# A change to a kernel

A Trainium2 kernel in raw Bass. Each change is traced through the code before it is run; then its result is given, and at the end why.

## The inputs

From the reference program:

~~~python
kernel_name = 'mk_rec_standalone_d1_rec_r8_23d28b'
_drawn_inputs = setup_inputs
def setup_inputs(seed: int=0):
    np.random.seed(seed)
    _w = jnp.asarray
    def _rec_inputs():
        import jax
        import jax.numpy as jnp
        _rk = jax.random.key(seed)
        r_inputs = -0.000611745 + 1.00059 * jax.random.normal(jax.random.fold_in(_rk, 1), (2048, 39, 16), jnp.float32)
        return r_inputs
    r_inputs = _rec_inputs()
    def _L0_rec_setup():
        import jax, jax.numpy as jnp
        import numpy as np
        B, M, K = (512, 39, 16)
        CIN_LAYERS = [128, 128, 128]
        key = jax.random.key(seed)
        ks = jax.random.split(key, 8)
        inputs = jax.random.normal(ks[0], (B, M, K), jnp.float32)
        params = {}
        h = M
        for i, f in enumerate(CIN_LAYERS):
            params[f'W{i}'] = jax.random.normal(ks[1 + 2 * i], (h * M, f), jnp.float32) * 0.05
            params[f'b{i}'] = jnp.zeros((f,), jnp.float32)
            h = f // 2
        out_size = sum((f // 2 for f in CIN_LAYERS))
        params['W_lin'] = jax.random.normal(ks[7], (out_size, 1), jnp.float32) * 0.05
        return {'inputs': inputs, **params}
    _L0_rec_all = _L0_rec_setup()
    _L0_rec_in = {k: v for k, v in _L0_rec_all.items() if k in ('W0', 'b0', 'W1', 'b1', 'W2', 'b2', 'W_lin')}
    del _L0_rec_all
    return {'r_inputs': r_inputs, 'L0_rec_W0': _L0_rec_in['W0'], 'L0_rec_b0': _L0_rec_in['b0'], 'L0_rec_W1': _L0_rec_in['W1'], 'L0_rec_b1': _L0_rec_in['b1'], 'L0_rec_W2': _L0_rec_in['W2'], 'L0_rec_b2': _L0_rec_in['b2'], 'L0_rec_W_lin': _L0_rec_in['W_lin']}
def setup_inputs(seed=0):
    import zlib
    import numpy as np
    out = dict(_drawn_inputs(seed))
    spreads = {'L0_rec_b0': (0.0, 0.1), 'L0_rec_b1': (0.0, 0.1), 'L0_rec_b2': (0.0, 0.458)}
    factors = {}
    for name, (base, spread) in spreads.items():
        noise = np.random.default_rng([zlib.crc32(name.encode()), seed]).standard_normal(out[name].shape)
        drawn = base * np.exp(spread * noise) if base else spread * noise
        out[name] = jnp.asarray(drawn.astype(out[name].dtype))
    for name, factor in factors.items():
        out[name] = (out[name] * factor).astype(out[name].dtype)
    return out
~~~

## The kernel

This version passes the check below.

~~~python
from contextlib import ExitStack
import concourse.bass as bass
from concourse import mybir
F32 = mybir.dt.float32
ALU = mybir.AluOpType
ACT = mybir.ActivationFunctionType
P = 128
QUAD = 32
BANK = 512
def cin_kernel(nc, x, w0, w0_mirror, w1, w2, b0, b1, b2, w_lin, out, dims):
    BATCH, M, K, F = dims
    HALF = F // 2
    NBLK = x.shape[0]
    NB = x.shape[2]
    BB = NB // K
    D = (M + 1) // 2
    DPC = P // M
    C0 = (D - 2) // DPC
    IC = M - QUAD
    ROWS0 = [DPC * M + (IC if c < 2 else 0) for c in range(C0)]
    QPT = P // QUAD
    T = M // QPT
    T2, T1 = T, T + 1
    CHUNKS = [(0, t) for t in range(T)] + [(0, T2)] + [(1, t) for t in range(T)] + [(0, T1)]
    CH = len(CHUNKS)
    X0_GROUPS = [(0, 1), (1, 2), (2, 4), (4, C0)]
    XB_GROUPS = [(0, 1), (1, 3), (3, 5), (5, T)]
    NH = NB // BANK
    RING = 10
    U = 2
    assert NH == 2 and 2 * CH % RING == 0 and NBLK % U == 0 and HALF == 2 * QUAD and M == QPT * T + 3
    assert D == DPC * C0 + 2 and DPC * M + IC <= P
    STEPS = NBLK // U
    ROT_LOADS = [DPC + 1, DPC + 1, DPC, DPC]
    BC_LOADS = [QPT] * len(XB_GROUPS) + [3]
    SMALL = 7
    TAIL = RING + 1
    LAST = NBLK - 1
    assert BATCH == P // QUAD * BANK
    with ExitStack() as ctx:
        def sb(name, shape):
            return ctx.enter_context(nc.sbuf_tensor(name, shape, F32))
        def ps(name, shape):
            return ctx.enter_context(nc.psum_tensor(name, shape, F32))
        def sem(name):
            return ctx.enter_context(nc.semaphore(name))
        w0_sb = sb("w0_sb", [P, C0 + 1, F])
        w1_sb = sb("w1_sb", [P, CH, F])
        w2_sb = sb("w2_sb", [P, CH, HALF])
        bias = sb("bias", [P, 3])
        wl_col = sb("wl_col", [P, 2])
        ones = sb("ones", [P, QUAD])
        x_rep = sb("x_rep", [P, NB])
        x_rot = sb("x_rot", [P, C0, NB])
        x_seed = sb("x_seed", [P, NB])
        x_rep_s = sb("x_rep_s", [P, BANK])
        x_rot_s = sb("x_rot_s", [P, BANK])
        x_bc = sb("x_bc", [P, U, T + 2, NB])
        prev = [[sb(f"prev{l}{a}", [P, NB]) for a in range(2)] for l in (1, 2)]
        prod = sb("prod", [P, RING, NB])
        w0m_sb = prod[:, RING - 1, 0:(C0 + 1) * F].rearrange("p (c f) -> p c f", f=F)
        res01 = sb("res01", [P, NB])
        res2 = sb("res2", [P, BANK])
        sum01 = sb("sum01", [P, BB])
        sum2 = sb("sum2", [P, BB])
        pool01 = sb("pool01", [P, BATCH])
        pool2 = sb("pool2", [P, BB + BATCH])
        y_sb = x_seed[:, 0:BANK]
        acc0 = ps("acc0", [P, NH, BANK])
        acc1 = ps("acc1", [P, NH, BANK])
        acc2 = ps("acc2", [P, BANK])
        acc_y = ps("acc_y", [P, BANK])
        w0_loaded = sem("w0_loaded")
        w0_cleared = sem("w0_cleared")
        w0_ready = sem("w0_ready")
        w1_loaded = sem("w1_loaded")
        w2_loaded = sem("w2_loaded")
        small_loaded = sem("small_loaded")
        ones_ready = sem("ones_ready")
        split_loaded = sem("split_loaded")
        rep_loaded = sem("rep_loaded")
        seed_cleared = sem("seed_cleared")
        seed_loaded = sem("seed_loaded")
        seed_spread = sem("seed_spread")
        rot_loaded = [sem(f"rot_loaded{g}") for g in range(len(X0_GROUPS))]
        bc_loaded = [[sem(f"bc_loaded{u}{g}") for g in range(len(XB_GROUPS) + 1)]
                     for u in range(U)]
        prod0_ready = sem("prod0_ready")
        prod_ready = sem("prod_ready")
        chunk_used = sem("chunk_used")
        acc0_full = sem("acc0_full")
        prev_ready = [sem(f"prev{l}_ready") for l in (1, 2)]
        res01_ready = sem("res01_ready")
        res2_ready = sem("res2_ready")
        res2_cleared = sem("res2_cleared")
        sum01_ready = sem("sum01_ready")
        sum2_ready = sem("sum2_ready")
        pooled = sem("pooled")
        y_ready = sem("y_ready")
        y_copied = sem("y_copied")
        y_stored = sem("y_stored")
        block = ctx.enter_context(nc.Block())
        @block.sync
        def _(sp):
            def rows_of(i, first, ap, col=0):
                base = x[i, first:first + 1, col:NB]
                return bass.AP(tensor=base.tensor, offset=base.offset, ap=ap)
            def load_pairs(i):
                for h in range(NH):
                    rows = slice(HALF * h, HALF * h + HALF)
                    src = rows_of(i, IC, [[NB, QUAD], [0, 2], [1, BANK]], BANK * h)
                    sp.dma_start(x_rep_s[rows, :], src).then_inc(split_loaded, 16)
                    src = rows_of(i, IC + D - 2, [[NB, QUAD], [NB, 2], [1, BANK]], BANK * h)
                    sp.dma_start(x_rot_s[rows, :], src).then_inc(split_loaded, 16)
                for r, n in ((0, 48), (48, 48), (96, ROWS0[0] - 96)):
                    sp.dma_start(x_rep[r:r + n, :], x[i, r % M:r % M + n, :]).then_inc(rep_loaded, 16)
                for g, (c0, c1) in enumerate(X0_GROUPS):
                    for d in range(DPC):
                        src = rows_of(i, DPC * c0 + d, [[NB, M], [DPC * NB, c1 - c0], [1, NB]])
                        sp.dma_start(x_rot[M * d:M * d + M, c0:c1, :], src).then_inc(rot_loaded[g], 16)
                    if g < 2:
                        src = x[i, D - 2 + g:D - 2 + g + IC, :]
                        sp.dma_start(x_rot[DPC * M:DPC * M + IC, g, :], src).then_inc(rot_loaded[g], 16)
            def load_bc(i, u):
                for g, (t0, t1) in enumerate(XB_GROUPS):
                    for q in range(QPT):
                        src = rows_of(i, QPT * t0 + q, [[0, QUAD], [QPT * NB, t1 - t0], [1, NB]])
                        sp.dma_start(x_bc[QUAD * q:QUAD * q + QUAD, u, t0:t1, :], src).then_inc(bc_loaded[u][g], 16)
                for q in range(2):
                    src = rows_of(i, QPT * T + q, [[0, HALF], [1, NB]])
                    sp.dma_start(x_bc[HALF * q:HALF * q + HALF, u, T2, :], src).then_inc(bc_loaded[u][-1], 16)
                src = rows_of(i, M - 1, [[0, P], [1, NB]])
                sp.dma_start(x_bc[:, u, T1, :], src).then_inc(bc_loaded[u][-1], 16)
            load_pairs(0)
            sp.dma_start(w1_sb[:], w1).then_inc(w1_loaded, 16)
            sp.dma_start(w2_sb[:], w2).then_inc(w2_loaded, 16)
            sp.wait_ge(acc0_full, 1)
            load_pairs(1)
            load_bc(1, 1)
            for i in range(U):
                sp.wait_ge(acc0_full, i + 2)
                load_pairs(i + 2)
                sp.wait_ge(prod_ready, i * (2 * CH) + 2 * CH)
                load_bc(i + 2, i)
            with sp.Fori(1, STEPS - 1) as j:
                for u in range(U):
                    i = j * U + u
                    sp.wait_ge(acc0_full, i + 2)
                    load_pairs(i + 2)
                    sp.wait_ge(prod_ready, i * (2 * CH) + 2 * CH)
                    load_bc(i + 2, u)
            sp.wait_ge(y_copied, 1)
            y_rows = x_seed[0:P - QUAD + 1:QUAD, 0:BANK]
            sp.dma_start(out, y_rows).then_inc(y_stored, 16)
            sp.wait_ge(y_stored, 16)
        @block.vector
        def _(dve):
            def seed(t):
                rows = ((0, HALF, T), (HALF, P, T + 1)) if t == T2 else ((0, P, T + 2 if t == T1 else t),)
                for r0, r1, row in rows:
                    nc.vector.stream_shuffle(x_bc[r0:r1, 0, t, :], x_seed[r0:r1, :],
                                             [row] * QUAD).then_inc(seed_spread, 1)
            def products0(i, seeds=()):
                dve.wait_ge(split_loaded, i * (32 * NH) + 32 * NH)
                nc.vector.tensor_tensor(x_rot_s[:], x_rot_s[:], x_rep_s[:], ALU.mult).then_inc(prod0_ready, 1)
                dve.wait_ge(rep_loaded, i * (16 * 3) + 16 * 3)
                for g, (c0, c1) in enumerate(X0_GROUPS):
                    dve.wait_ge(rot_loaded[g], i * (16 * ROT_LOADS[g]) + 16 * ROT_LOADS[g])
                    for c in range(c0, c1):
                        r = x_rot[0:ROWS0[c], c, :]
                        nc.vector.tensor_tensor(r, r, x_rep[0:ROWS0[c], :], ALU.mult).then_inc(prod0_ready, 1)
                        for t in seeds[c:c + 1]:
                            seed(t)
            def product(layer, c, u, slot):
                a, t = CHUNKS[c]
                old, new = prev[layer - 1][a], x_bc[:, u, t, :]
                if t < T1:
                    mul = nc.vector.tensor_tensor(prod[:, slot, :], old[:], new, ALU.mult)
                elif layer == 2:
                    mul = nc.vector.tensor_tensor(prod[0:HALF, slot, :], old[0:HALF, :], new[0:HALF], ALU.mult)
                else:
                    for h in range(NH):
                        k, n = slice(HALF * h, HALF * h + HALF), slice(BANK * h, BANK * h + BANK)
                        mul = nc.vector.tensor_tensor(prod[k, slot, n], old[k, n], new[k, n], ALU.mult)
                mul.then_inc(prod_ready, 1)
            def products1_seeded():
                spread_by = {T2: T + 2, T1: T + 3}
                for c, (a, t) in enumerate(CHUNKS):
                    if a == 0 or t == T1:
                        dve.wait_ge(seed_spread, spread_by.get(t, t + 1))
                    if t == 0:
                        dve.wait_ge(prev_ready[0], a + 1)
                    dve.wait_ge(chunk_used, c + 1)
                    product(1, c, 0, c % RING)
                    if c in (4, 6, 8):
                        seed({4: T - 1, 6: T2, 8: T1}[c])
            def products1(i, u, loads, first, phase=0):
                group = {t0: g for g, (t0, _) in enumerate(XB_GROUPS)}
                group[T2] = len(XB_GROUPS)
                for c, (a, t) in enumerate(CHUNKS):
                    if a == 0 and t in group:
                        dve.wait_ge(bc_loaded[u][group[t]], loads * (16 * BC_LOADS[group[t]]))
                    if t == 0:
                        dve.wait_ge(prev_ready[0], i * 2 + a + 1)
                    dve.wait_ge(chunk_used, first + c + 1)
                    product(1, c, u, (phase + c) % RING)
            def products2(i, u, first, part=range(CH)):
                for c in part:
                    a, t = CHUNKS[c]
                    if t == 0:
                        dve.wait_ge(prev_ready[1], i * 2 + a + 1)
                    dve.wait_ge(chunk_used, first + c + 1)
                    product(2, c, u, c % RING)
                    if c == TAIL:
                        dve.wait_ge(res01_ready, i * 2 + 3)
                        channel_sum(sum01, res01).then_inc(sum01_ready, 1)
            def channel_sum(total, res):
                return nc.vector.tensor_reduce(total[:], res[:].rearrange("p (k b) -> p b k", b=BB),
                                               mybir.AxisListType.X, ALU.add)
            def channel_sum2(i):
                dve.wait_ge(res2_ready, i + 1)
                channel_sum(sum2, res2).then_inc(sum2_ready, 1)
            nc.vector.memset(ones[:], 1.0).then_inc(ones_ready, 1)
            nc.vector.memset(res2[:], 0.0).then_inc(res2_cleared, 1)
            dve.sem_inc(sum01_ready, 1)
            dve.wait_ge(w0_loaded, 32)
            nc.vector.memset(w0m_sb[0:M, 0, :], 0.0).then_inc(w0_cleared, 1)
            dve.wait_ge(w0_cleared, 1)
            nc.vector.tensor_tensor(w0_sb[:], w0_sb[:], w0m_sb, ALU.add).then_inc(w0_ready, 1)
            dve.wait_ge(seed_loaded, 16 * 2 * QPT)
            seed(0)
            seed(1)
            products0(0, range(2, 2 + C0))
            for i in range(U):
                if i == 0:
                    products1_seeded()
                else:
                    products1(i, i, 1, i * (2 * CH))
                channel_sum2(i)
                products0(i + 1)
                products2(i, i, i * (2 * CH) + CH)
            with dve.Fori(1, STEPS - 1) as j:
                for u in range(U):
                    i = j * U + u
                    products1(i, u, j + u, i * (2 * CH))
                    channel_sum2(i)
                    products0(i + 1)
                    products2(i, u, i * (2 * CH) + CH)
            n = (LAST - 1) * (2 * CH)
            products1(LAST - 1, 0, STEPS - 1, n)
            channel_sum2(LAST - 1)
            products0(LAST)
            products2(LAST - 1, 0, n + CH, range(TAIL))
            products1(LAST, 1, STEPS, n + CH + TAIL, TAIL)
            products2(LAST - 1, 0, n + 2 * CH, range(TAIL, CH))
            products2(LAST, 1, n + 3 * CH)
            channel_sum2(LAST)
            channel_sum2(NBLK)
            dve.wait_ge(y_ready, 1)
            nc.vector.tensor_copy(y_sb, acc_y[:]).then_inc(y_copied, 1)
        @block.gpsimd
        def _(pool):
            nc.gpsimd.memset(x_seed[:], 0.0).then_inc(seed_cleared, 1)
        @block.tensor
        def _(pe):
            def split(acc, w, rhs, start, stop):
                for h in range(NH):
                    k = slice(HALF * h, HALF * h + HALF)
                    mm = nc.tensor.matmul(acc[:, h, :], w[k, :], rhs[h], start=start, stop=stop)
                return mm
            def full(acc, w, rhs, start, stop):
                for h in range(NH):
                    mm = nc.tensor.matmul(acc[:, h, :], w, rhs[:, BANK * h:BANK * h + BANK], start=start, stop=stop)
                return mm
            def keep_warm(n):
                for _ in range(n):
                    nc.tensor.matmul(acc_y[:], res2[:, 0:P], res2[:], start=True, stop=True)
            def layer0(i, first=False):
                if not first:
                    pe.wait_ge(res01_ready, i * 2)
                pe.wait_ge(prod0_ready, i * (C0 + 1) + 1)
                split(acc0, w0_sb[:, C0, :], [x_rot_s[0:HALF, :], x_rot_s[HALF:P, :]], True, False)
                for c in range(C0):
                    pe.wait_ge(prod0_ready, i * (C0 + 1) + c + 2)
                    k = ROWS0[c]
                    mm = full(acc0, w0_sb[0:k, c, :], x_rot[0:k, c, :], False, c == C0 - 1)
                mm.then_inc(acc0_full, 1)
            def layer1(i, first, phase=0):
                pe.wait_ge(res01_ready, i * 2 + 1)
                for c in range(CH):
                    pe.wait_ge(prod_ready, first + c + 1)
                    s = (phase + c) % RING
                    if c < CH - 1:
                        mm = full(acc1, w1_sb[:, c, :], prod[:, s, :], c == 0, False)
                    else:
                        mm = split(acc1, w1_sb[:, c, :], [prod[0:HALF, s, 0:BANK], prod[HALF:P, s, BANK:NB]],
                                   False, True)
                    mm.then_inc(chunk_used, 1)
            def layer2(i, first, part=range(CH)):
                pe.wait_ge(w2_loaded, 16)
                pe.wait_ge(res2_ready, i + 1)
                for c in part:
                    if c < CH - 1:
                        pe.wait_ge(prod_ready, first + (c + 1 if c < CH - 2 else CH))
                    k = P if c < CH - 1 else HALF
                    for h in range(NH):
                        mm = nc.tensor.matmul(acc2[HALF * h:HALF * h + HALF, :], w2_sb[0:k, c, :],
                                              prod[0:k, c % RING, BANK * h:BANK * h + BANK],
                                              start=(c == 0), stop=(c == CH - 1))
                    mm.then_inc(chunk_used, 1)
            pe.sem_inc(chunk_used, RING)
            pe.wait_ge(res2_cleared, 1)
            keep_warm(5)
            pe.wait_ge(w0_ready, 1)
            layer0(0, first=True)
            keep_warm(4)
            pe.wait_ge(w1_loaded, 16)
            with pe.Fori(0, STEPS - 1) as j:
                for u in range(U):
                    i = j * U + u
                    layer1(i, i * (2 * CH))
                    layer0(i + 1)
                    layer2(i, i * (2 * CH) + CH)
            n = (LAST - 1) * (2 * CH)
            layer1(LAST - 1, n)
            layer0(LAST)
            layer2(LAST - 1, n + CH, range(TAIL))
            layer1(LAST, n + CH + TAIL, TAIL)
            layer2(LAST - 1, n + 2 * CH, range(TAIL, CH))
            layer2(LAST, n + 3 * CH)
            pe.wait_ge(ones_ready, 1)
            for g, (pool, skip) in enumerate(((pool01, 0), (pool2, BB))):
                pe.wait_ge(pooled, 2 * NBLK + g)
                for q in range(P // QUAD):
                    mm = nc.tensor.matmul(acc_y[QUAD * q:QUAD * q + QUAD, :], ones[:],
                                          pool[:, skip + BANK * q:skip + BANK * q + BANK],
                                          start=(g == 0), stop=(g == 1))
            mm.then_inc(y_ready, 1)
        @block.scalar
        def _(act):
            def spread(dst, acc, layer):
                src = acc[HALF:P, :, :].rearrange("p h n -> p (h n)")
                for g in range(2):
                    op = nc.scalar.activation(dst[0][HALF * g:HALF * g + HALF, :], src, ACT.Relu,
                                              bias=bias[HALF:P, layer:layer + 1])
                op.then_inc(prev_ready[layer], 1)
                for q in range(QPT):
                    h = HALF + QUAD * ((q + 1) % 2)
                    op = nc.scalar.activation(dst[1][QUAD * q:QUAD * q + QUAD, :],
                                              acc[h:h + QUAD, :, :].rearrange("p h n -> p (h n)"), ACT.Relu,
                                              bias=bias[h:h + QUAD, layer:layer + 1])
                op.then_inc(prev_ready[layer], 1)
            def keep01(acc, layer):
                nc.scalar.activation(res01[HALF * layer:HALF * layer + HALF, :],
                                     acc[0:HALF, :, :].rearrange("p h n -> p (h n)"), ACT.Relu,
                                     bias=bias[0:HALF, layer:layer + 1]).then_inc(res01_ready, 1)
            def evacuate0(i):
                act.wait_ge(acc0_full, i + 1)
                spread(prev[0], acc0, 0)
                act.wait_ge(sum01_ready, i + 1)
                keep01(acc0, 0)
            def evacuate1(i, used):
                act.wait_ge(chunk_used, used + RING)
                spread(prev[1], acc1, 1)
                keep01(acc1, 1)
            def evacuate2(i, used):
                act.wait_ge(chunk_used, used + RING)
                act.wait_ge(sum2_ready, i + 1)
                nc.scalar.activation(res2[:], acc2[:], ACT.Relu, bias=bias[:, 2:3]).then_inc(res2_ready, 1)
            def weigh(pool, column, total, g):
                act.wait_ge(small_loaded, 16 * SMALL)
                nc.scalar.activation(pool[:, bass.ds(column, BB)], total[:], ACT.Copy,
                                     scale=wl_col[:, g:g + 1]).then_inc(pooled, 1)
            def weigh01(i):
                act.wait_ge(sum01_ready, i + 2)
                weigh(pool01, i * BB, sum01, 0)
            def weigh2(i):
                act.wait_ge(sum2_ready, i + 1)
                weigh(pool2, i * BB, sum2, 1)
            act.dma_start(w0_sb[:], w0).then_inc(w0_loaded, 16)
            act.dma_start(w0m_sb, w0_mirror).then_inc(w0_loaded, 16)
            act.wait_ge(seed_cleared, 1)
            for q in range(QPT):
                base = x[0, q:q + 1, :]
                rows = bass.AP(tensor=base.tensor, offset=base.offset, ap=[[QPT * NB, T], [1, NB]])
                act.dma_start(x_seed[QUAD * q:QUAD * q + T, :], rows).then_inc(seed_loaded, 16)
                act.dma_start(x_seed[QUAD * q + T:QUAD * q + T + 3, :], x[0, QPT * T:M, :]).then_inc(seed_loaded, 16)
            act.dma_start(bias[:, 0:1], b0).then_inc(small_loaded, 16)
            act.dma_start(bias[:, 1:2], b1).then_inc(small_loaded, 16)
            for g in range(2):
                act.dma_start(bias[HALF * g:HALF * g + HALF, 2:3], b2[0:HALF, :]).then_inc(small_loaded, 16)
                act.dma_start(wl_col[HALF * g:HALF * g + HALF, 1:2],
                              w_lin[2 * HALF:3 * HALF, :]).then_inc(small_loaded, 16)
            act.dma_start(wl_col[:, 0:1], w_lin[0:2 * HALF, :]).then_inc(small_loaded, 16)
            act.sem_inc(res01_ready, 1)
            act.wait_ge(res2_cleared, 1)
            nc.scalar.activation(sum2[0:1, 0:1], res2[0:1, 0:1], ACT.Relu)
            act.sem_inc(res2_ready, 1)
            act.wait_ge(small_loaded, 16 * SMALL)
            evacuate0(0)
            with act.Fori(0, STEPS - 1) as j:
                for u in range(U):
                    i = j * U + u
                    weigh2(i)
                    evacuate1(i, i * (2 * CH) + CH)
                    evacuate0(i + 1)
                    weigh01(i)
                    evacuate2(i, i * (2 * CH) + 2 * CH)
            n = (LAST - 1) * (2 * CH)
            weigh2(LAST - 1)
            evacuate1(LAST - 1, n + CH)
            evacuate0(LAST)
            weigh01(LAST - 1)
            act.wait_ge(prod_ready, n + 3 * CH)
            evacuate1(LAST, n + 2 * CH + TAIL)
            evacuate2(LAST - 1, n + 3 * CH)
            weigh2(LAST)
            weigh01(LAST)
            evacuate2(LAST, n + 4 * CH)
            weigh2(NBLK)
def kernel(r_inputs, L0_rec_W0, L0_rec_b0, L0_rec_W1, L0_rec_b1, L0_rec_W2, L0_rec_b2, L0_rec_W_lin):
    import numpy as np
    import concourse.bacc as bacc
    from concourse.bass_utils import run_bass_kernel_spmd
    x, W0, W1, W2 = (np.asarray(a) for a in (r_inputs, L0_rec_W0, L0_rec_W1, L0_rec_W2))
    BATCH, M, K = x.shape
    F = W0.shape[1]
    H = F // 2
    BB = 1024 // K
    D = (M + 1) // 2
    xb = x.reshape(BATCH // BB, BB, M, K).transpose(0, 2, 3, 1).reshape(BATCH // BB, M, K * BB)
    xb = np.concatenate([xb, xb[:, 0:D - 1]], axis=1)
    C0, IC = 6, M - 32
    c, p = np.meshgrid(np.arange(C0), np.arange(128), indexing="ij")
    extra = (p >= 3 * M) & (c < 2) & (p < 3 * M + IC)
    d, i = np.where(extra, D - 2 + c, 3 * c + np.minimum(p // M, 2)), p % M
    split = np.arange(128) % 64
    d = np.concatenate([d, D - 2 + split[None] % 2]).T
    i = np.concatenate([i, IC + split[None] // 2]).T
    W0 = W0.reshape(M, M, F)
    w0, w0_mirror = W0[i, (i + d) % M], W0[(i + d) % M, i]
    T = M // 4
    chunks = [(0, t) for t in range(T + 1)] + [(1, t) for t in range(T)] + [(0, T + 1)]
    q, r = np.divmod(np.arange(128), 32)
    h = np.stack([32 * ((q + a) % 2) + r for a, _ in chunks], axis=1)
    m = np.stack([4 * t + q if t < T else 4 * T + q // 2 if t == T else 0 * q + M - 1 for _, t in chunks], axis=1)
    w1, w2 = W1[h * M + m], W2[h * M + m][:, :, 0:H]
    ins = {"x": xb, "w0": w0, "w0_mirror": w0_mirror, "w1": w1, "w2": w2,
           "b0": np.asarray(L0_rec_b0).reshape(F, 1), "b1": np.asarray(L0_rec_b1).reshape(F, 1),
           "b2": np.asarray(L0_rec_b2).reshape(F, 1), "w_lin": np.asarray(L0_rec_W_lin)}
    nc = bacc.Bacc("TRN2", target_bir_lowering=False, num_devices=1, dynamic_dma_scratch_size=1024)
    arrays, args = {}, []
    for name, v in ins.items():
        arrays[name] = np.ascontiguousarray(v)
        args.append(nc.dram_tensor(name, v.shape, mybir.dt.from_np(v.dtype), kind="ExternalInput").ap())
    args.append(nc.dram_tensor("out", (4, BATCH // 4), F32, kind="ExternalOutput").ap())
    cin_kernel(nc, *args, (BATCH, M, K, F))
    r = run_bass_kernel_spmd(nc, [arrays], core_ids=[0])
    return r.results[0]["out"].reshape(BATCH, 1)
~~~

## The check

Each version is built for the chip and then run in the instruction-level simulator with its race detector on. The run must end, and the outputs must be finite and agree with the reference within bounds. A version can fail by a data race, a semaphore race, a deadlock, NaN or inf, wrong values, a read of memory that it has not written, or a refusal by the build. The simulator fills memory that was never written with NaN and refuses most reads of bytes that still belong to an earlier tile. The race detector takes semaphore waits and drains, with what follows from them, as order. Queue order serves between TensorE's matmuls and transposes, except in the row-tile case below; on another engine it does not order a compute instruction's write after an earlier compute instruction's read, whatever the distance. It also counts as data races, when nothing orders them, two engines on one PSUM bank and 32-partition quadrant, reads included; two matmuls from different row tiles of one tiling mode into one bank and quadrant; and two Pool instructions in which different Q7 cores both read or both write the same 16 partitions, the cores being counted from each operand's start partition. A wait on an engine's compute instruction covers its earlier compute instructions. Most reads of SBUF or PSUM bytes last written under another tensor's name are refused, padding included.

## Change 1, to the kernel above

~~~diff
--- before.py
+++ after.py
@@ -23,6 +23,10 @@
     T2, T1 = T, T + 1
     CHUNKS = [(0, t) for t in range(T)] + [(0, T2)] + [(1, t) for t in range(T)] + [(0, T1)]
     CH = len(CHUNKS)
+    ORDER = [CH - 1] + list(range(CH - 1))
+    RUNS = [(0, 1), (1, 1), (2, 2), (4, 2), (6, 2), (8, 2), (10, 1), (11, 1), (12, 2), (14, 2), (16, 2), (18, 2)]
+    RUN_OF = [n for n, (_, w) in enumerate(RUNS) for _ in range(w)]
+    NR = len(RUNS)
     X0_GROUPS = [(0, 1), (1, 2), (2, 4), (4, C0)]
     XB_GROUPS = [(0, 1), (1, 3), (3, 5), (5, T)]
     NH = NB // BANK
@@ -32,9 +36,10 @@
     assert D == DPC * C0 + 2 and DPC * M + IC <= P
     STEPS = NBLK // U
     ROT_LOADS = [DPC + 1, DPC + 1, DPC, DPC]
-    BC_LOADS = [QPT] * len(XB_GROUPS) + [3]
+    BC_T1, BC_T2 = len(XB_GROUPS), len(XB_GROUPS) + 1
+    BC_LOADS = [QPT] * len(XB_GROUPS) + [1, 2]
     SMALL = 7
-    TAIL = RING + 1
+    TAIL_RUNS, TAIL = 8, 12
     LAST = NBLK - 1
     assert BATCH == P // QUAD * BANK
     with ExitStack() as ctx:
@@ -75,19 +80,22 @@
         w0_ready = sem("w0_ready")
         w1_loaded = sem("w1_loaded")
         w2_loaded = sem("w2_loaded")
+        w2_ready = sem("w2_ready")
         small_loaded = sem("small_loaded")
         ones_ready = sem("ones_ready")
         split_loaded = sem("split_loaded")
+        pairs_asked = sem("pairs_asked")
         rep_loaded = sem("rep_loaded")
         seed_cleared = sem("seed_cleared")
         seed_loaded = sem("seed_loaded")
         seed_spread = sem("seed_spread")
         rot_loaded = [sem(f"rot_loaded{g}") for g in range(len(X0_GROUPS))]
-        bc_loaded = [[sem(f"bc_loaded{u}{g}") for g in range(len(XB_GROUPS) + 1)]
+        bc_loaded = [[sem(f"bc_loaded{u}{g}") for g in range(len(XB_GROUPS) + 2)]
                      for u in range(U)]
         prod0_ready = sem("prod0_ready")
         prod_ready = sem("prod_ready")
         chunk_used = sem("chunk_used")
+        split_used = sem("split_used")
         acc0_full = sem("acc0_full")
         prev_ready = [sem(f"prev{l}_ready") for l in (1, 2)]
         res01_ready = sem("res01_ready")
@@ -105,13 +113,14 @@
             def rows_of(i, first, ap, col=0):
                 base = x[i, first:first + 1, col:NB]
                 return bass.AP(tensor=base.tensor, offset=base.offset, ap=ap)
-            def load_pairs(i):
+            def load_split(i):
                 for h in range(NH):
                     rows = slice(HALF * h, HALF * h + HALF)
                     src = rows_of(i, IC, [[NB, QUAD], [0, 2], [1, BANK]], BANK * h)
                     sp.dma_start(x_rep_s[rows, :], src).then_inc(split_loaded, 16)
                     src = rows_of(i, IC + D - 2, [[NB, QUAD], [NB, 2], [1, BANK]], BANK * h)
                     sp.dma_start(x_rot_s[rows, :], src).then_inc(split_loaded, 16)
+            def load_pairs(i):
                 for r, n in ((0, 48), (48, 48), (96, ROWS0[0] - 96)):
                     sp.dma_start(x_rep[r:r + n, :], x[i, r % M:r % M + n, :]).then_inc(rep_loaded, 16)
                 for g, (c0, c1) in enumerate(X0_GROUPS):
@@ -128,26 +137,39 @@
                         sp.dma_start(x_bc[QUAD * q:QUAD * q + QUAD, u, t0:t1, :], src).then_inc(bc_loaded[u][g], 16)
                 for q in range(2):
                     src = rows_of(i, QPT * T + q, [[0, HALF], [1, NB]])
-                    sp.dma_start(x_bc[HALF * q:HALF * q + HALF, u, T2, :], src).then_inc(bc_loaded[u][-1], 16)
+                    sp.dma_start(x_bc[HALF * q:HALF * q + HALF, u, T2, :], src).then_inc(bc_loaded[u][BC_T2], 16)
                 src = rows_of(i, M - 1, [[0, P], [1, NB]])
-                sp.dma_start(x_bc[:, u, T1, :], src).then_inc(bc_loaded[u][-1], 16)
+                sp.dma_start(x_bc[:, u, T1, :], src).then_inc(bc_loaded[u][BC_T1], 16)
+            load_split(0)
             load_pairs(0)
             sp.dma_start(w1_sb[:], w1).then_inc(w1_loaded, 16)
             sp.dma_start(w2_sb[:], w2).then_inc(w2_loaded, 16)
+            sp.wait_ge(split_used, 1)
+            load_split(1)
             sp.wait_ge(acc0_full, 1)
             load_pairs(1)
             load_bc(1, 1)
-            for i in range(U):
-                sp.wait_ge(acc0_full, i + 2)
-                load_pairs(i + 2)
-                sp.wait_ge(prod_ready, i * (2 * CH) + 2 * CH)
-                load_bc(i + 2, i)
+            sp.wait_ge(split_used, 2)
+            load_split(2)
+            sp.wait_ge(acc0_full, 2)
+            load_pairs(2)
+            sp.wait_ge(prod_ready, 2 * NR)
+            load_bc(2, 0)
+            sp.wait_ge(split_used, 3)
+            load_split(3)
+            sp.wait_ge(acc0_full, 3)
+            load_pairs(3)
+            sp.wait_ge(prod_ready, 4 * NR)
+            load_bc(3, 1)
             with sp.Fori(1, STEPS - 1) as j:
                 for u in range(U):
                     i = j * U + u
+                    sp.wait_ge(split_used, i + 2)
+                    load_split(i + 2)
                     sp.wait_ge(acc0_full, i + 2)
+                    sp.sem_inc(pairs_asked, 1)
                     load_pairs(i + 2)
-                    sp.wait_ge(prod_ready, i * (2 * CH) + 2 * CH)
+                    sp.wait_ge(prod_ready, i * (2 * NR) + 2 * NR)
                     load_bc(i + 2, u)
             sp.wait_ge(y_copied, 1)
             y_rows = x_seed[0:P - QUAD + 1:QUAD, 0:BANK]
@@ -160,58 +182,64 @@
                 for r0, r1, row in rows:
                     nc.vector.stream_shuffle(x_bc[r0:r1, 0, t, :], x_seed[r0:r1, :],
                                              [row] * QUAD).then_inc(seed_spread, 1)
-            def products0(i, seeds=()):
+            def product_split(i):
                 dve.wait_ge(split_loaded, i * (32 * NH) + 32 * NH)
                 nc.vector.tensor_tensor(x_rot_s[:], x_rot_s[:], x_rep_s[:], ALU.mult).then_inc(prod0_ready, 1)
+            def products0(i, seeds=()):
                 dve.wait_ge(rep_loaded, i * (16 * 3) + 16 * 3)
                 for g, (c0, c1) in enumerate(X0_GROUPS):
                     dve.wait_ge(rot_loaded[g], i * (16 * ROT_LOADS[g]) + 16 * ROT_LOADS[g])
                     for c in range(c0, c1):
                         r = x_rot[0:ROWS0[c], c, :]
                         nc.vector.tensor_tensor(r, r, x_rep[0:ROWS0[c], :], ALU.mult).then_inc(prod0_ready, 1)
-                        for t in seeds[c:c + 1]:
-                            seed(t)
-            def product(layer, c, u, slot):
-                a, t = CHUNKS[c]
+                        if c < len(seeds):
+                            seed(seeds[c])
+            def product(layer, n, u, phase=0):
+                pos, w = RUNS[n]
+                a, t = CHUNKS[ORDER[pos]]
+                s = (phase + pos) % RING
                 old, new = prev[layer - 1][a], x_bc[:, u, t, :]
-                if t < T1:
-                    mul = nc.vector.tensor_tensor(prod[:, slot, :], old[:], new, ALU.mult)
-                elif layer == 2:
-                    mul = nc.vector.tensor_tensor(prod[0:HALF, slot, :], old[0:HALF, :], new[0:HALF], ALU.mult)
+                if w == 2:
+                    twice = old[:].rearrange("p (o n) -> p o n", o=1).to_broadcast([P, w, NB])
+                    mul = nc.vector.tensor_tensor(prod[:, s:s + w, :], twice, x_bc[:, u, t:t + w, :], ALU.mult)
+                elif layer == 1 and t == T1:
+                    for h in range(NH):
+                        k, cols = slice(HALF * h, HALF * h + HALF), slice(BANK * h, BANK * h + BANK)
+                        mul = nc.vector.tensor_tensor(prod[k, s, cols], old[k, cols], new[k, cols], ALU.mult)
                 else:
-                    for h in range(NH):
-                        k, n = slice(HALF * h, HALF * h + HALF), slice(BANK * h, BANK * h + BANK)
-                        mul = nc.vector.tensor_tensor(prod[k, slot, n], old[k, n], new[k, n], ALU.mult)
+                    mul = nc.vector.tensor_tensor(prod[:, s, :], old[:], new, ALU.mult)
                 mul.then_inc(prod_ready, 1)
             def products1_seeded():
-                spread_by = {T2: T + 2, T1: T + 3}
-                for c, (a, t) in enumerate(CHUNKS):
-                    if a == 0 or t == T1:
-                        dve.wait_ge(seed_spread, spread_by.get(t, t + 1))
-                    if t == 0:
-                        dve.wait_ge(prev_ready[0], a + 1)
-                    dve.wait_ge(chunk_used, c + 1)
-                    product(1, c, 0, c % RING)
-                    if c in (4, 6, 8):
-                        seed({4: T - 1, 6: T2, 8: T1}[c])
+                spread = {0: 1, 1: 2, 2: 4, 3: 6, 4: 8, 5: 10, 6: 12}
+                late = {2: (6,), 3: (7, 8), 4: (T2,)}
+                for n, (pos, w) in enumerate(RUNS):
+                    if n in spread:
+                        dve.wait_ge(seed_spread, spread[n])
+                    if pos in (0, 11):
+                        dve.wait_ge(prev_ready[0], 1 if pos == 0 else 2)
+                    dve.wait_ge(chunk_used, pos + w)
+                    product(1, n, 0)
+                    for t in late.get(n, ()):
+                        seed(t)
             def products1(i, u, loads, first, phase=0):
                 group = {t0: g for g, (t0, _) in enumerate(XB_GROUPS)}
-                group[T2] = len(XB_GROUPS)
-                for c, (a, t) in enumerate(CHUNKS):
+                group[T1], group[T2] = BC_T1, BC_T2
+                for n, (pos, w) in enumerate(RUNS):
+                    a, t = CHUNKS[ORDER[pos]]
                     if a == 0 and t in group:
                         dve.wait_ge(bc_loaded[u][group[t]], loads * (16 * BC_LOADS[group[t]]))
-                    if t == 0:
-                        dve.wait_ge(prev_ready[0], i * 2 + a + 1)
-                    dve.wait_ge(chunk_used, first + c + 1)
-                    product(1, c, u, (phase + c) % RING)
-            def products2(i, u, first, part=range(CH)):
-                for c in part:
-                    a, t = CHUNKS[c]
-                    if t == 0:
-                        dve.wait_ge(prev_ready[1], i * 2 + a + 1)
-                    dve.wait_ge(chunk_used, first + c + 1)
-                    product(2, c, u, c % RING)
-                    if c == TAIL:
+                    if pos in (0, 11):
+                        dve.wait_ge(prev_ready[0], i * 2 + (1 if pos == 0 else 2))
+                    dve.wait_ge(chunk_used, first + pos + w)
+                    product(1, n, u, phase)
+            def products2(i, u, first, part=range(NR)):
+                for n in part:
+                    pos, w = RUNS[n]
+                    if pos in (0, 11):
+                        dve.wait_ge(prev_ready[1], i * 2 + (1 if pos == 0 else 2))
+                    dve.wait_ge(chunk_used, first + pos + w)
+                    product(2, n, u)
+                    if n == TAIL_RUNS:
                         dve.wait_ge(res01_ready, i * 2 + 3)
                         channel_sum(sum01, res01).then_inc(sum01_ready, 1)
             def channel_sum(total, res):
@@ -227,32 +255,37 @@
             nc.vector.memset(w0m_sb[0:M, 0, :], 0.0).then_inc(w0_cleared, 1)
             dve.wait_ge(w0_cleared, 1)
             nc.vector.tensor_tensor(w0_sb[:], w0_sb[:], w0m_sb, ALU.add).then_inc(w0_ready, 1)
+            product_split(0)
             dve.wait_ge(seed_loaded, 16 * 2 * QPT)
-            seed(0)
-            seed(1)
-            products0(0, range(2, 2 + C0))
-            for i in range(U):
-                if i == 0:
-                    products1_seeded()
-                else:
-                    products1(i, i, 1, i * (2 * CH))
-                channel_sum2(i)
-                products0(i + 1)
-                products2(i, i, i * (2 * CH) + CH)
+            products0(0, [T1, 0, 1, 2, 3])
+            seed(4)
+            seed(5)
+            products1_seeded()
+            channel_sum2(0)
+            product_split(1)
+            products0(1)
+            products2(0, 0, CH)
+            product_split(2)
+            products1(1, 1, 1, 2 * CH)
+            channel_sum2(1)
+            products0(2)
+            products2(1, 1, 3 * CH)
             with dve.Fori(1, STEPS - 1) as j:
                 for u in range(U):
                     i = j * U + u
+                    product_split(i + 1)
                     products1(i, u, j + u, i * (2 * CH))
                     channel_sum2(i)
                     products0(i + 1)
                     products2(i, u, i * (2 * CH) + CH)
             n = (LAST - 1) * (2 * CH)
+            product_split(LAST)
             products1(LAST - 1, 0, STEPS - 1, n)
             channel_sum2(LAST - 1)
             products0(LAST)
-            products2(LAST - 1, 0, n + CH, range(TAIL))
+            products2(LAST - 1, 0, n + CH, range(TAIL_RUNS))
             products1(LAST, 1, STEPS, n + CH + TAIL, TAIL)
-            products2(LAST - 1, 0, n + 2 * CH, range(TAIL, CH))
+            products2(LAST - 1, 0, n + 2 * CH, range(TAIL_RUNS, NR))
             products2(LAST, 1, n + 3 * CH)
             channel_sum2(LAST)
             channel_sum2(NBLK)
@@ -261,6 +294,9 @@
         @block.gpsimd
         def _(pool):
             nc.gpsimd.memset(x_seed[:], 0.0).then_inc(seed_cleared, 1)
+            pool.wait_ge(seed_cleared, 1)
+            pool.wait_ge(w2_loaded, 16)
+            nc.gpsimd.memset(w2_sb[HALF:P, CH - 1, :], 0.0).then_inc(w2_ready, 1)
         @block.tensor
         def _(pe):
             def split(acc, w, rhs, start, stop):
@@ -275,59 +311,68 @@
             def keep_warm(n):
                 for _ in range(n):
                     nc.tensor.matmul(acc_y[:], res2[:, 0:P], res2[:], start=True, stop=True)
-            def layer0(i, first=False):
-                if not first:
-                    pe.wait_ge(res01_ready, i * 2)
+            def layer0_split(i):
                 pe.wait_ge(prod0_ready, i * (C0 + 1) + 1)
-                split(acc0, w0_sb[:, C0, :], [x_rot_s[0:HALF, :], x_rot_s[HALF:P, :]], True, False)
+                split(acc0, w0_sb[:, C0, :], [x_rot_s[0:HALF, :], x_rot_s[HALF:P, :]],
+                      True, False).then_inc(split_used, 1)
+            def layer0(i):
                 for c in range(C0):
                     pe.wait_ge(prod0_ready, i * (C0 + 1) + c + 2)
                     k = ROWS0[c]
                     mm = full(acc0, w0_sb[0:k, c, :], x_rot[0:k, c, :], False, c == C0 - 1)
                 mm.then_inc(acc0_full, 1)
-            def layer1(i, first, phase=0):
+            def layer1(i, runs, phase=0, ahead=True):
                 pe.wait_ge(res01_ready, i * 2 + 1)
-                for c in range(CH):
-                    pe.wait_ge(prod_ready, first + c + 1)
-                    s = (phase + c) % RING
-                    if c < CH - 1:
-                        mm = full(acc1, w1_sb[:, c, :], prod[:, s, :], c == 0, False)
+                for pos, c in enumerate(ORDER):
+                    pe.wait_ge(prod_ready, runs + RUN_OF[pos] + 1)
+                    s = (phase + pos) % RING
+                    if pos == 0:
+                        split(acc1, w1_sb[:, c, :], [prod[0:HALF, s, 0:BANK], prod[HALF:P, s, BANK:NB]],
+                              True, False).then_inc(chunk_used, 1)
+                        if ahead:
+                            pe.wait_ge(res01_ready, i * 2 + 2)
+                            layer0_split(i + 1)
                     else:
-                        mm = split(acc1, w1_sb[:, c, :], [prod[0:HALF, s, 0:BANK], prod[HALF:P, s, BANK:NB]],
-                                   False, True)
-                    mm.then_inc(chunk_used, 1)
-            def layer2(i, first, part=range(CH)):
-                pe.wait_ge(w2_loaded, 16)
+                        full(acc1, w1_sb[:, c, :], prod[:, s, :], False, pos == CH - 1).then_inc(chunk_used, 1)
+            def layer2(i, runs, part=range(CH)):
                 pe.wait_ge(res2_ready, i + 1)
-                for c in part:
-                    if c < CH - 1:
-                        pe.wait_ge(prod_ready, first + (c + 1 if c < CH - 2 else CH))
-                    k = P if c < CH - 1 else HALF
+                for pos in part:
+                    pe.wait_ge(prod_ready, runs + RUN_OF[pos] + 1)
                     for h in range(NH):
-                        mm = nc.tensor.matmul(acc2[HALF * h:HALF * h + HALF, :], w2_sb[0:k, c, :],
-                                              prod[0:k, c % RING, BANK * h:BANK * h + BANK],
-                                              start=(c == 0), stop=(c == CH - 1))
+                        mm = nc.tensor.matmul(acc2[HALF * h:HALF * h + HALF, :], w2_sb[:, ORDER[pos], :],
+                                              prod[:, pos % RING, BANK * h:BANK * h + BANK],
+                                              start=(pos == 0), stop=(pos == CH - 1))
                     mm.then_inc(chunk_used, 1)
             pe.sem_inc(chunk_used, RING)
             pe.wait_ge(res2_cleared, 1)
             keep_warm(5)
             pe.wait_ge(w0_ready, 1)
-            layer0(0, first=True)
+            layer0_split(0)
+            layer0(0)
             keep_warm(4)
             pe.wait_ge(w1_loaded, 16)
-            with pe.Fori(0, STEPS - 1) as j:
+            layer1(0, 0, ahead=False)
+            pe.wait_ge(res01_ready, 2)
+            layer0_split(1)
+            layer0(1)
+            pe.wait_ge(w2_ready, 1)
+            layer2(0, NR)
+            layer1(1, 2 * NR)
+            layer0(2)
+            layer2(1, 3 * NR)
+            with pe.Fori(1, STEPS - 1) as j:
                 for u in range(U):
                     i = j * U + u
-                    layer1(i, i * (2 * CH))
+                    layer1(i, i * (2 * NR))
                     layer0(i + 1)
-                    layer2(i, i * (2 * CH) + CH)
-            n = (LAST - 1) * (2 * CH)
+                    layer2(i, i * (2 * NR) + NR)
+            n = (LAST - 1) * (2 * NR)
             layer1(LAST - 1, n)
             layer0(LAST)
-            layer2(LAST - 1, n + CH, range(TAIL))
-            layer1(LAST, n + CH + TAIL, TAIL)
-            layer2(LAST - 1, n + 2 * CH, range(TAIL, CH))
-            layer2(LAST, n + 3 * CH)
+            layer2(LAST - 1, n + NR, range(TAIL))
+            layer1(LAST, n + NR + TAIL_RUNS, TAIL, ahead=False)
+            layer2(LAST - 1, n + 2 * NR, range(TAIL, CH))
+            layer2(LAST, n + 3 * NR)
             pe.wait_ge(ones_ready, 1)
             for g, (pool, skip) in enumerate(((pool01, 0), (pool2, BB))):
                 pe.wait_ge(pooled, 2 * NBLK + g)
@@ -411,7 +456,7 @@
             evacuate1(LAST - 1, n + CH)
             evacuate0(LAST)
             weigh01(LAST - 1)
-            act.wait_ge(prod_ready, n + 3 * CH)
+            act.wait_ge(prod_ready, (LAST - 1) * (2 * NR) + 3 * NR)
             evacuate1(LAST, n + 2 * CH + TAIL)
             evacuate2(LAST - 1, n + 3 * CH)
             weigh2(LAST)
~~~

### Trace

1. Hunks in order.
- Constants: adds `ORDER`, `RUNS`, `RUN_OF`, `NR`; splits the T1/T2 load counts; `TAIL_RUNS, TAIL = 8, 12`.
- Semaphores: adds `w2_ready`, `pairs_asked`, `split_used`, and one more `bc_loaded` per u.
- SP: `load_split` (x_rep_s, x_rot_s) leaves `load_pairs`; it is gated by `split_used`; `prod_ready` is counted in runs.
- DVE: `product_split` separated; products run one or two slots at a time with a broadcast `old`; the seed order changes.
- Pool: zeroes `w2_sb[HALF:P, CH - 1, :]`.
- PE: `layer0_split` moves inside `layer1`; T1 goes first; layer 2 uses all 128 rows.
- ACT: one tail wait is recounted.

2. Numbers. M=39, T=9, T2=9, T1=10, CH=20, NBLK=32, STEPS=16, LAST=31. `ORDER` = 19,0..18, so pos 0 is (0,T1), 1..9 are (0,0..8), 10 is (0,T2), 11..19 are (1,0..8). Widths sum to 20 in 12 runs, so NR=12. Double runs begin at 2,4,6,8 (t=1,3,5,7; a=0) and 12,14,16,18 (t=1,3,5,7; a=1). Neither a nor a t gap is crossed. Slots at phase 0 for pos 8 and 18 are 8,9; at phase 12, pos 2 gives 4,5, pos 6 gives 8,9 and pos 8 gives 0,1. No slice `s:s + w` passes slot 9.

3. Is the ring reuse still guarded? A run waits `chunk_used >= first + pos + w`; PE starts the count at 10. The last slot's earlier chunk is global index first+pos+w-11, and completing it brings the count to first+pos+w. PE waits `runs + RUN_OF[pos] + 1`, the run holding that position. Both sides close. w0m_sb in slot 9 is read by the DVE add; run 5 overwrites it after the run-0 wait on `prev_ready[0]`, which follows acc0_full and so `w0_ready`.

4. Broadcast: `old[:].rearrange("p (o n) -> p o n", o=1).to_broadcast([P, w, NB])` gives a stride-0 middle dim, count 2. Output `prod[:, s:s + w, :]` and `x_bc[:, u, t:t + w, :]` are [128,2,1024]. These are three patterns of three dims, which the scalar-operands page of the Trainium skill gives for this layout, and all start at partition 0, so the quadrant hang condition on the Vector page is absent. The repeated element is only in a source. Whether `to_broadcast` takes a size-1 middle dim is not printed; the shape is the natural one.

5. Seeds: can a wait precede its shuffle for ever? Order of shuffles: T1,0,1,2,3 (c=0..4), then 4, 5: counts 1..7. Waits: run 0 needs 1, run 1 needs 2, run 2 (t=1,2) 4, run 3 (t=3,4) 6. After run 2 comes seed 6 (8), and run 4 (t=5,6) needs 8. After run 3 come 7 and 8 (10), and run 5 needs 10. After run 4 T2 gives two increments (12), and run 6 needs 12. Each is met by earlier instructions.

6. x_bc loads. `BC_LOADS` is [4,4,4,4,1,2]; T1 has one DMA on index 4, T2 two on index 5. Group starts 0,1,3,5 coincide with run starts 1,2,4,6 by t, so every a=0 double run waits for its whole group. For i=2: u=0, loads=1, met by `load_bc(2, 0)`; i=3: loads=2, met by `load_bc(1, 1)` and `load_bc(3, 1)`. Overwrite of x_bc[u] waits `prod_ready` at i*24+24, both product layers of i.

7. Split buffers. `load_split(i+2)` waits `split_used` i+2. `layer0_split(0)` makes 1, and `layer0_split(i+1)` makes i+2. That matmul follows prod0_ready of the DVE multiply, so both readers of x_rep_s and x_rot_s are done. split_loaded rises by 64 per block and the next load cannot start before DVE has passed its wait. The DVE order is split(i+1), six of block i+1, split(i+2): prod0_ready counts 7 per block, in order.

8. Does the early `layer0_split(i + 1)` deadlock or hit acc0 while ACT reads it? res01_ready starts at 1; keep01 of evacuate0(i) makes 2i+2. PE waits 2i+2, so spread and keep are complete. evacuate0(i) needs sum01_ready i+1, from run 8 of products2(i-1), which needs res01_ready 2i+1 (evacuate1(i-1)) and layer 2 of i-1, earlier on PE. DVE issues `product_split(i + 1)` before `products1(i, ...)`; its load waits for split_used i+1, made inside layer1(i-1). For i=1, `product_split(2)` needs split_used 2, from the plain `layer0_split(1)`. No cycle.

9. PE banks. In layer1 the split writes acc1 bank 0 from rows 0-63 and bank 1 from rows 64-127, then acc0's two banks likewise: no bank gets two row tiles. start=True there covers all 128 output partitions, so by the PSUM page the later full matmuls add onto it. `acc2` halves use different quadrants, each started at pos 0. acc1 is rewritten only after res01_ready 2i+1.

10. Layer 2's T1 chunk now reads 128 rows. prod is fully written by the `else` branch; rows 64-127 meet zeroed w2 rows, so the duplicate h rows add nothing. Pool waits w2_loaded 16, PE waits w2_ready before the first layer2. Pool core numbering from partition 64 puts core 0 on rows core 4 cleared in x_seed; `pool.wait_ge(seed_cleared, 1)` orders the pair. Layer 1's T1 writes and reads the same two half-blocks.

11. prev buffers. evacuate0(i+1) follows acc0_full i+2, after all of layer1(i) and hence all products1(i) reads. evacuate1(i) follows layer1(i), later on PE than layer2(i-1), so the products2(i-1) reads are finished. DVE waits at pos 0 and 11 are 2i+1 and 2i+2, where a changes.

12. Tail. Runs 0..7 cover pos 0..11, which is 12 = TAIL. Layer 1 of LAST starts at chunk n+32, slot 2, phase 12; PE runs n+20 onward. The remainder starts at chunk n+52 = n+2CH+12, and PE asks run n+33 for pos 12, matching. ACT's wait is 30*24+36: 12+8+12+4 runs, after which prev[1] is free. The final run of that part needs 50 chunks consumed relative to n; layer1(LAST) supplies 52. Run 8's sum waits res01_ready 63, made by evacuate1(30); evacuate0(31) has released prev[0] before waiting on that sum. It closes.

13. `sp.sem_inc(pairs_asked, 1)` has no waiter; 28 increments harm nothing. SP loads cover blocks up to 31 as before, and no buffer grows.

14. Weighing: no fault was found. The riskiest new access is the early acc0 write inside layer1, closed by `pe.wait_ge(res01_ready, i * 2 + 2)`. What remains open is the builder's taste for the broadcast operand. The forecast is a pass.

Verdict before the run: it passes the check (chance of passing: 88 in 100).

### Result

The version passed the check. It also gave the right result on a Trainium2 chip.

## Why change 1 passed

A near version failed with a data race:

~~~text
RaceCondition: Serialization hazard (Pool instruction with Q7 core 4 writing SBUF partitions 64-79 then Pool instruction with Q7 core 0 writing SBUF partitions 64-79): the earlier instruction is Pool instruction #5 and engine Pool is only synchronized with Pool instructions through #4 when the current instruction issues; two Q7 cores both reading, or both writing, the same 16 SBUF partitions at the same time can corrupt data and hang the Pool engine (seen on trn2 hardware). Make the Pool engine wait for the earlier instruction's completion before it issues the current one.
Earlier instruction:
[cut]
~~~

From that version to this one:

~~~diff
--- before.py
+++ after.py
@@ -295,4 +295,5 @@
         def _(pool):
             nc.gpsimd.memset(x_seed[:], 0.0).then_inc(seed_cleared, 1)
+            pool.wait_ge(seed_cleared, 1)
             pool.wait_ge(w2_loaded, 16)
             nc.gpsimd.memset(w2_sb[HALF:P, CH - 1, :], 0.0).then_inc(w2_ready, 1)
~~~

The easiest place to break was the new second Pool instruction. `nc.gpsimd.memset(x_seed[:], 0.0)` starts at partition 0, so Q7 core 4 writes partitions 64-79. The added `nc.gpsimd.memset(w2_sb[HALF:P, CH - 1, :], 0.0)` starts at partition 64, and since cores are counted from the operand's start, core 0 writes those same partitions. The tensors differ; the partitions do not.

The deciding rule, from the message and the stated check, is that two Pool instructions whose different cores write the same 16 partitions need a completion wait or an explicit drain between them. The GPSIMD page adds that consecutive Pool instructions are no barrier between cores. `pool.wait_ge(w2_loaded, 16)` reports a DMA, not the first memset. `pool.wait_ge(seed_cleared, 1)` waits on that memset's own increment. The near version lacks only this line, and its message reports core 4 then core 0 on partitions 64-79; the instruction text is cut, but these two memsets are the only Pool compute instructions written, only the second starts at partition 64, and the added wait on the first one's increment removes the fault.

The rest holds through counted waits: `pe.wait_ge(res01_ready, i * 2 + 2)` before the early acc0 write, `dve.wait_ge(chunk_used, first + pos + w)` for two-slot runs, and `pe.wait_ge(w2_ready, 1)` before layer 2 reads the zeroed rows.

The trace in hindsight. The forecast was right. Step 10 decided it: it put core 0 on rows that core 4 had cleared and named `pool.wait_ge(seed_cleared, 1)`, the one line the near version lacks. Step 14 ranked the early acc0 write as riskiest instead; that wait is sound, but only the Pool wait has a failing run behind it.

The recount agrees: 12 runs, seed counts 1, 2, 4, 6, 8, 10, 12, tail chunks n+32 and n+52, 50 needed against 52 supplied, 28 `pairs_asked` increments. Step 4 left open how `to_broadcast` treats the size-1 middle dim; the pass settles that the builder takes it and the values come out right.

To carry over. When a change adds a second Pool instruction on a partition slice, count the Q7 cores from each operand's start partition, and where different cores write the same 16 partitions look for a Pool wait that covers the earlier instruction, on its own semaphore or a later Pool compute instruction's, or for an explicit drain, even if the tensors differ.
